# A change to a kernel

A Trainium2 kernel in raw Bass. Each change is traced through the code before it is run; then its result is given, and at the end why.

## The inputs

The reference program's inputs, by name, type and shape:

~~~text
x: float32 [16, 64, 256]
ctx_2048: float32 [16, 64, 256]
g_xattn: float32 [1]
g_ffn: float32 [1]
L0_xattn_ln_w: float32 [256]
L0_xattn_ln_b: float32 [256]
L0_xattn_wq: float32 [2048, 256]
L0_xattn_wq_scale: float32 []
L0_xattn_q_in_scale: float32 [256]
L0_xattn_wqx: float32 [2048, 256]
L0_xattn_wqx_scale: float32 []
L0_xattn_qx_in_scale: float32 [256]
L0_xattn_wk: float32 [1024, 256]
L0_xattn_wk_scale: float32 []
L0_xattn_k_in_scale: float32 [256]
L0_xattn_wv: float32 [1024, 256]
L0_xattn_wv_scale: float32 []
L0_xattn_v_in_scale: float32 [256]
L0_xattn_w_kv_x: float32 [2048, 256]
L0_xattn_qln_w: float32 [128]
L0_xattn_qln_b: float32 [128]
L0_xattn_kln_w: float32 [128]
L0_xattn_kln_b: float32 [128]
L0_xattn_qxln_w: float32 [128]
L0_xattn_qxln_b: float32 [128]
L0_xattn_kxln_w: float32 [128]
L0_xattn_kxln_b: float32 [128]
L0_xattn_wproj: float32 [256, 4096]
L0_xattn_proj_w_scale: float32 []
L0_xattn_proj_in_scale: float32 []
L0_xattn_proj_smooth: float32 [4096]
L0_ffn_router_w: float32 [16, 256]
L0_ffn_router_bias: float32 [16]
L0_ffn_Wu: float32 [16, 256, 128]
L0_ffn_Wg: float32 [16, 256, 128]
L0_ffn_Wd: float32 [16, 128, 256]
L0_ffn_Su: float32 [1, 256, 256]
L0_ffn_Sg: float32 [1, 256, 256]
L0_ffn_Sd: float32 [1, 256, 256]
~~~

## The kernel

This version passes the check below. Parts that the changes do not touch are left out, as marked.

~~~python
from contextlib import ExitStack
import numpy as np
import concourse.bass as bass
from concourse import mybir
F32 = mybir.dt.float32
F16 = mybir.dt.float16
BF16 = mybir.dt.bfloat16
U16 = mybir.dt.uint16
U32 = mybir.dt.uint32
ALU = mybir.AluOpType
ACT = mybir.ActivationFunctionType
AX = mybir.AxisListType
P = 128
NB, S, H = 16, 64, 256
TOK = NB * S
NT = TOK // P
HC = H // P
D = 128
NH, G = 16, 8
NE, TOPK, FE = 16, 2, 128
NSH = 2
NX = NE + NSH
EPS = 1e-5
FP8_MAX = 448.0
SCORE_SCALE = 1.0 / float(np.sqrt(D))
WKV_SCALE = 64.0
WF_SCALE = 16.0
NROW = 3 * NE + 1
COL = {}
# ... lines 30 to 34 left out
    COL[_name] = (_n, _n + _w)
    _n += _w
NCOL = _n
BANKS = [("k", 0), ("q", 0), ("q", 1), ("v", 0),
         ("k", 1), ("q", 2), ("q", 3), ("v", 1),
# ... lines 40 to 45 stand in the diff
    eng.wait_ge(sem, value)
def live(n, back):
    return not isinstance(n, int) or 0 <= n - back < 4 * NT
def run_steps(eng, step, between={}):
# ... lines 50 to 53 left out
            step(t, c)
# ... lines 55 to 61 stand in the diff
            return ctx.enter_context(nc.sbuf_tensor(name, shape, dt))
        def bank(name):
            return ctx.enter_context(nc.psum_tensor(name, [P, 512], F32))
        def sem(name):
            return ctx.enter_context(nc.semaphore(name))
        NU = 4
        NHT = NT // 2
        XW = 4 * HC * P
        proj_ps = [bank("proj_ps0"), bank("proj_ps1")]
        headT_ps = bank("headT_ps")
        probT_ps = bank("probT_ps")
        score_ps = bank("score_ps")
        pv_ps = [bank("pv_ps0"), bank("pv_ps1")]
        out_ps = bank("out_ps")
        wide_ps = [score_ps, out_ps, pv_ps[0], pv_ps[1]]
        xs = sb("xs", [P, NT * H], F32)
# ... lines 78 to 91 stand in the diff
        xn = rot[:, 0:4, :].rearrange("p a b -> p (a b)")
        xT = sb("xT", [P, HC, TOK], F32)
        xin = sb("xin", [P, XW], BF16)
        xpr = sb("xpr", [P, XW], F32)
# ... lines 96 to 102 stand in the diff
        reg1 = sb("reg1", [P, 2048], F32)
        reg2 = sb("reg2", [P, 2048], F32)
        prob = [reg1[:, 512 * i:512 * i + 512] for i in range(2)]
        probn = [reg1[:, 1024 + 512 * i:1536 + 512 * i] for i in range(2)]
        ctx_st = reg2[:, :]
# ... lines 108 to 115 stand in the diff
        ys = sb("ys", [P, 1024], F16)
        mx = sb("mx", [P, 8], F32)
        sm = sb("sm", [P, 8], F32)
# ... lines 119 to 136 stand in the diff
        tmv = sb("tmv", [P, NT, 2], F32)
        tw = sb("tw", [P, 8, NT], F32)
# ... lines 139 to 148 left out
        ht = [wkv_stage[:, 1024 + 512 * i:1536 + 512 * i] for i in range(2)]
        hf = [XHf[:, 4096 + 1024 * i:5120 + 1024 * i].bitcast(F32) for i in range(2)]
# ... lines 151 to 157 stand in the diff
        rws = tail[:, 1728:1760].rearrange("p (c e) -> p c e", c=HC)
        NTE = NT * NE
        ctxhf, ctxlf = [a[:, :, :].rearrange("p c t -> p (c t)").bitcast(F32) for a in (ctxh, ctxl)]
        rt = [ctxhf[:, NTE * i:NTE * (i + 1)].rearrange("p (t e) -> p t e", t=NT) for i in range(8)]
        m8 = ctxlf[:, 0:64].rearrange("p (t k) -> p t k", t=NT)
        i8 = ctxlf[:, 64:128].bitcast(U32).rearrange("p (t k) -> p t k", t=NT)
# ... lines 164 to 169 stand in the diff
        ld_x = [sem("ld_x0"), sem("ld_x1")]
        ld_cols = sem("ld_cols")
# ... lines 172 to 177 stand in the diff
        prep_done = sem("prep_done")
# ... lines 179 to 187 left out
        xclip_done = sem("xclip_done")
        xabs_done = sem("xabs_done")
# ... lines 190 to 202 stand in the diff
        achain = sem("achain")
        var_done = sem("var_done")
        log_done = sem("log_done")
        root_done = sem("root_done")
        nchain = sem("nchain")
# ... lines 208 to 214 stand in the diff
        score_done = sem("score_done")
# ... lines 216 to 220 left out
        probn_done = sem("probn_done")
        prob_hi = sem("prob_hi")
# ... lines 223 to 231 stand in the diff
        abs_done = sem("abs_done")
# ... lines 233 to 266 left out
        def _(sp):
# ... lines 268 to 271 left out
            sp.wait_ge(ld_w["k"], 16)
# ... lines 273 to 280 stand in the diff
                ge(sp, we_hi, n - 1)
                sp.dma_start(wst[par], wffn[bass.ds(e, 1), :, :].rearrange("a p n -> p (a n)")
                             if not isinstance(e, int) else wffn[e, :, :]).then_inc(we_ld[par], 16)
# ... lines 284 to 291 left out
            for t in range(NT):
                sp.wait_ge(y_ready, t + 1)
                sp.dma_start(out[t * P:(t + 1) * P, :], yo[t]).then_inc(stored, 16)
# ... lines 295 to 324 stand in the diff
                                 ctxh[:, :, :].rearrange("p c t -> p (c t)"), ALU.subtract)\
                  .then_inc(ctx_ready, 1)
            gp.wait_ge(prep_done, 1)
            def chained(sem, ins, count):
                ins.then_inc(sem, 1)
                gp.wait_ge(sem, count)
# ... lines 331 to 403 stand in the diff
                gp.dma_start(rws, rwT.rearrange("(c p) e -> p c e", p=P)).then_inc(ld_tail, 16)
            run_steps(gp, step, {NU * NT: load_tail})
            def low(n, j):
                gp.wait_ge(hid_hi, n + 1)
                ge(gp, down_done, n - 3)
                gp.tensor_tensor(hl[j % 4], hf[j % 2], hh[j % 4], ALU.subtract).then_inc(hid_lo, 1)
# ... lines 410 to 414 left out
        @block.scalar
# ... lines 416 to 421 stand in the diff
            act.activation(th[:, :], colv[:, a:a + 2], ACT.Tanh).then_inc(tanh_done, 1)
            act.preload_act_table_set("natural_log_exp_and_others")
            def root(n, src, mid, dst):
                act.wait_ge(ln_in, n + 1)
# ... lines 426 to 459 stand in the diff
                act.wait_ge(log_done, n + 1)
                act.activation(r0[:, :], vl[:, :], ACT.Exp, scale=-0.5).then_inc(root_done, 1)
            def norm_bank0(n, c):
# ... lines 463 to 474 stand in the diff
                    dst = kT[:, c % 2, :, :]
                act.activation(dst, headT_ps[:, :].rearrange("p (h t) -> p h t", h=4), ACT.Identity,
                               scale=col(kind + "w"), bias=col(kind + "b")).then_inc(headT_evac, 1)
            def expo(w, s):
# ... lines 479 to 491 stand in the diff
                if proj:
# ... lines 493 to 497 left out
                if proj:
                    evacuate(n, c, 1)
# ... lines 500 to 521 stand in the diff
                act.activation(zh[:, c, dst], z_ps[half][c][:, :], ACT.Copy)
                act.activation(zT[:, c, dst], z_ps[half][c][:, :], ACT.Copy).then_inc(z_evac, 1)
# ... lines 524 to 530 left out
            def split_hi(n, j):
                act.wait_ge(we_ld[j % 2], 16 * (n // 2 + 1) if isinstance(n, int) else 8 * (n - j % 2) + 16)
# ... lines 533 to 560 left out
            for j in range(4):
# ... lines 562 to 568 stand in the diff
                for j in range(NHT):
                    t = NHT * half + j
                    mm = pe.transpose(wide_ps[k][:, j * P:(j + 1) * P],
                                      xn[:, t * H + c * P:t * H + c * P + P], idf[:, :])
                mm.then_inc(xT_done, 1)
# ... lines 574 to 604 stand in the diff
            def head_transposes(n, c, i):
                pe.wait_ge((norm0_done, norm1_done, norm2_done)[i], n + 1)
                ge(pe, headT_evac, 3 * n + i)
                for h in range(4):
                    if i > 0:
                        dst = headT_ps[:, :].rearrange("p (g b h s) -> p g b h s", g=2, b=2, h=2)\
# ... lines 611 to 614 left out
                mm.then_inc(headT_done, 1)
            def scores(w, s):
                pe.wait_ge(headT_evac, 3 * w + 3)
                ge(pe, sub_done, w)
                for g in range(4):
                    for b in range(2):
                        mm = pe.matmul(score_ps[:, (2 * g + b) * S:(2 * g + b + 1) * S], qT[:, s, 2 * g + b, :],
# ... lines 622 to 636 stand in the diff
                    for b in range(2):
# ... lines 638 to 644 left out
                mm.then_inc(pv_done, 1)
            def output(w, u, tile):
# ... lines 647 to 649 left out
                for h in range(8):
                    mm = pe.matmul(out_ps[:, 0:H], catq[u % 2][:, h * P:(h + 1) * P], wp[:, 8 * u + h, :],
                                   start=(u == 0 and h == 0), stop=(u == NU - 1 and h == 7))
                mm.then_inc(op_done, 1)
# ... lines 654 to 660 stand in the diff
                    pe.wait_ge(z_evac, HC * half + c)
                for j in range(NHT):
                    mm = pe.transpose(z_ps[half][c][:, j * P:(j + 1) * P],
                                      xn2[half][:, j * H + c * P:j * H + c * P + P], idf[:, :])
                mm.then_inc(z_done, 1)
            def router(half):
                pe.wait_ge(z_evac, HC * (half + 1))
# ... lines 668 to 675 left out
            def step(t, c):
# ... lines 677 to 698 left out
                if heads:
                    head_transposes(n - 1, before, 1)
# ... lines 701 to 710 stand in the diff
                for j in range(NHT):
                    mm = pe.transpose(cps[0:NROW, j * P:(j + 1) * P], cbt[:, NHT * half + j, 0:NROW], idb)
                mm.then_inc(combT_done, 1)
# ... lines 714 to 782 left out
        def _(ve):
            links = [0]
            def link(ins):
                links[0] += 1
                ins.then_inc(dchain, 1)
                ve.wait_ge(dchain, links[0])
# ... lines 789 to 803 left out
            a0, b0 = COL["in_k"][0], COL["in_qx"][1]
            ve.reciprocal(sinv[:, :], colv[:, a0:b0])
            a0, b0 = COL["smooth"]
            ve.reciprocal(smi[:, :], colv[:, a0:b0])
# ... lines 808 to 820 stand in the diff
            link(ve.tensor_scalar(gate[:, 2:3], gate[:, 0:1], col("s_pin"), None, ALU.mult))
            row_stats(0, NT, ld_x)
            var, mean = tmv[:, :, 1], tmv[:, :, 0]
            ve.tensor_scalar(tw[:, 0, :], var, EPS, None, ALU.add).then_inc(ln_in, 1)
# ... lines 825 to 829 left out
            ve.tensor_scalar(tw[:, 0, :], tw[:, 5, :], EPS, None, ALU.add).then_inc(ln_in, 1)
# ... lines 831 to 834 left out
            for t in range(NT):
                ins = ve.tensor_scalar(xn[:, t * H:(t + 1) * H], xs[:, t * H:(t + 1) * H],
# ... lines 837 to 844 stand in the diff
                ve.wait_ge(clip, n + 1)
                ve.tensor_scalar(ya[:, :].bitcast(U16), y.bitcast(U16), 0x7FFF, None,
                                 ALU.bitwise_and).then_inc(absolute, 1)
                ve.wait_ge(absolute, n + 1)
                ve.tensor_scalar(ym[:, :], ya[:, :], 128.0, 3.0, ALU.mult, ALU.max).then_inc(mag, 1)
                ve.wait_ge(mag, n + 1)
                ve.tensor_tensor(ys[:, :], y, ym[:, :], ALU.add).then_inc(big, 1)
                ve.wait_ge(big, n + 1)
                if wait_free:
                    wait_free()
# ... lines 855 to 887 stand in the diff
                ve.tensor_reduce(mx[:, :], s3, AX.X, ALU.max).then_inc(max_done, 1)
                ve.wait_ge(max_done, w + 1)
                ge(ve, probn_done, w - 1)
                ve.tensor_tensor(prob[s].rearrange("p (g t) -> p g t", t=S), s3,
                                 mx[:, :].unsqueeze(2).to_broadcast([P, 8, S]),
                                 ALU.subtract).then_inc(sub_done, 1)
            def softmax_sum(w, s):
                ve.wait_ge(exp_done, w + 1)
                ve.tensor_reduce(sm[:, :], prob[s].rearrange("p (g t) -> p g t", t=S), AX.X,
                                 ALU.add).then_inc(sum_done, 1)
                ve.wait_ge(sum_done, w + 1)
                ve.reciprocal(rinv[:, s, :], sm[:, :]).then_inc(rinv_done, 1)
            def over_smooth(w, u):
# ... lines 901 to 907 left out
                ins.then_inc(y_done, 1)
# ... lines 909 to 912 left out
            def residual(t):
                ve.wait_ge(op_done, NU * (t + 1))
                xt = xs[:, bass.ds(t * H, H)]
                ve.scalar_tensor_tensor(xt, out_ps[:, 0:H], gate[:, 2:3], xt, ALU.mult, ALU.add)\
                  .then_inc(res_done, 1)
# ... lines 918 to 928 stand in the diff
                if proj:
                    stats(n, c, 0)
                    stats(n, c, 1)
# ... lines 932 to 937 stand in the diff
                    residual(t - 1)
# ... lines 939 to 949 stand in the diff
                row_stats(r.start, r.stop)
                ve.tensor_scalar(tw[:, 0, r], var[:, r], EPS, None, ALU.add).then_inc(ln_in, 1)
            def rows_scale(half):
                r = slice(NHT * half, NHT * half + NHT)
                ve.wait_ge(ln_root, 3 + half)
# ... lines 955 to 962 stand in the diff
                                           tw[:, 2, t:t + 1], tn[:, 1, t:t + 1], ALU.mult, ALU.add)
                ins.then_inc(xn_done, 1)
            def z_low(half, c):
                sl = slice(half * 512, half * 512 + 512)
                ve.wait_ge(z_evac, HC * half + c + 1)
                ve.tensor_tensor(zl[:, c, sl], zT[:, c, sl], zh[:, c, sl], ALU.subtract).then_inc(zl_done, 1)
# ... lines 969 to 1076 left out
def kernel(**inputs):
# ... lines 1078 to 1080 left out
    at = {k[len("L0_xattn_"):]: a for k, a in v.items() if k.startswith("L0_xattn_")}
# ... lines 1082 to 1087 stand in the diff
        [per_row(at[k]) for k in ("ln_w", "ln_b", "k_in_scale", "q_in_scale", "v_in_scale", "qx_in_scale",
# ... lines 1089 to 1092 left out
    rowc = np.concatenate([np.broadcast_to(ff["router_bias"][None, :], (P, NE)),
                           np.broadcast_to(np.arange(NE, dtype=np.float32)[None, :], (P, NE))], axis=1)
    sel = np.zeros((NROW, NX, P), np.float32)
# ... lines 1096 to 1101 left out
    wffn = np.concatenate([up(ff["Wu"], ff["Su"]), up(ff["Wg"], ff["Sg"]),
# ... lines 1103 to 1111 stand in the diff
    for name, a in arrays.items():
        a = np.ascontiguousarray(a)
        feed["in_" + name] = a
        args.append(nc.dram_tensor("in_" + name, a.shape, mybir.dt.from_np(a.dtype), kind="ExternalInput").ap())
    args.append(nc.dram_tensor("out_y", (TOK, H), F32, kind="ExternalOutput").ap())
# ... lines 1117 to 1119 left out
~~~

## The check

Each version is built for the chip and then run in the instruction-level simulator with its race detector on. The run must end, and the outputs must be finite and agree with the reference within bounds. A version can fail by a data race, a semaphore race, a deadlock, NaN or inf, wrong values, a read of memory that it has not written, or a refusal by the build. The simulator fills memory that was never written with NaN and refuses most reads of bytes that still belong to an earlier tile. The race detector takes semaphore waits and drains, with what follows from them, as order. Queue order serves between TensorE's matmuls and transposes, except in the row-tile case below; on another engine it does not order a compute instruction's write after an earlier compute instruction's read, whatever the distance. It also counts as data races, when nothing orders them, two engines on one PSUM bank and 32-partition quadrant, reads included; two matmuls from different row tiles of one tiling mode into one bank and quadrant; and two Pool instructions in which different Q7 cores both read or both write the same 16 partitions, the cores being counted from each operand's start partition. A wait on an engine's compute instruction covers its earlier compute instructions. Most reads of SBUF or PSUM bytes last written under another tensor's name are refused, padding included.

## Change 1, to the kernel above

~~~diff
--- before.py
+++ after.py
@@ -40,6 +40,12 @@
          ("kx", 0), ("qx", 0), ("qx", 1), ("vx", 0),
          ("kx", 1), ("qx", 2), ("qx", 3), ("vx", 1)]
 XORDER = ("k", "q", "v", "qx")
+FOLDS = [(kind, b, c) for group in (BANKS[0:4], BANKS[4:8], BANKS[8:12], BANKS[12:16])
+         for kind, b in group for c in range(2)]
+NFOLD = len(FOLDS) // 4
+ON_PE = [0]
+for _kind, _b, _c in FOLDS:
+    ON_PE.append(ON_PE[-1] + (_kind != "vx"))
 def ge(eng, sem, value):
     if isinstance(value, int) and value <= 0:
         return
@@ -55,7 +61,7 @@
     for n in range(4 * (NT - 1), 4 * NT + 4):
         between.get(n, lambda: None)()
         step(n // 4, n % 4)
-def build(nc, x, cols, rowc, ident, sel, ctxT, wkvT, wqT, wkT, wvT, wqxT, wpT, rwT, wffn, out):
+def build(nc, x, cols, rowc, ident, cen, sel, ctxT, wkvN, wqN, wkN, wvN, wqxN, wpT, rwT, wffn, out):
     ctx = ExitStack()
     with ctx:
         def sb(name, shape, dt):
@@ -78,14 +84,23 @@
         colv = sb("colv", [P, NCOL], F32)
         rowv = sb("rowv", [P, 2 * NE], F32)
         idf = sb("idf", [P, P], F32)
-        XHf = sb("XH", [P, NT * XW], F16)
-        XLf = sb("XL", [P, NT * XW], F16)
+        cenf = sb("cenf", [P, P], F32)
+        cenb = sb("cenb", [P, P], BF16)
+        idb0 = sb("idb0", [P, P], BF16)
+        arena = sb("arena", [P, 32768], F16)
+        xq = arena[:, 0:NT * XW]
+        NW = {"k": G * D, "q": NH * D, "v": G * D, "qx": NH * D}
+        whi, wlo, o = {}, {}, NT * XW
+        for part in (whi, wlo):
+            for kind in XORDER:
+                part[kind] = arena[:, o:o + HC * NW[kind]].rearrange("p (c o) -> p c o", c=HC)
+                o += HC * NW[kind]
         ctxh = sb("ctxh", [P, HC, TOK], F16)
         ctxl = sb("ctxl", [P, HC, TOK], F16)
         wkvh = sb("wkvh", [P, HC, 2 * G * D], F16)
         wkvl = sb("wkvl", [P, HC, 2 * G * D], F16)
-        wb = {"q": sb("wq_sb", [P, HC, NH * D], BF16), "k": sb("wk_sb", [P, HC, G * D], BF16),
-              "v": sb("wv_sb", [P, HC, G * D], BF16), "qx": sb("wqx_sb", [P, HC, NH * D], BF16)}
+        XHf = arena[:, 0:8192]
+        XLf = arena[:, 8192:16384]
         wp = sb("wp_sb", [P, 2 * NH, H], BF16)
         rot = sb("rot", [P, 6, 512], F32)
         raw = [[rot[:, 3 * i + b, :] for b in range(3)] for i in range(2)]
@@ -96,7 +111,6 @@
         xn2 = [xpr[:, :], rot[:, 3:5, :].rearrange("p a b -> p (a b)")]
         qT = sb("qT", [P, 2, 8, P], F32)
         kT = sb("kT", [P, 2, 4, P], F32)
-        vf = sb("vf", [P, 2, 512], F32)
         vh = sb("vh", [P, NU, 512], F16)
         vl16 = sb("vl16", [P, NU, 512], F16)
         wkv_stage = sb("wkv_stage", [P, 4096], F32)
@@ -108,8 +122,13 @@
         probT = [reg2[:, 512 * i:512 * i + 512].bitcast(F16) for i in range(2)]
         catq = [reg2[:, 1024 + 512 * i:1536 + 512 * i].bitcast(BF16) for i in range(2)]
         wkv_st = wkv_stage[:, :]
-        probs = sb("probs", [P, 2, 1024], F16)
-        idh = sb("idh", [P, P], F16)
+        wpf = wp[:, :, :].rearrange("p h o -> p (h o)")
+        wraw = {"q": wpf[:, 0:4096], "qx": wpf[:, 4096:8192],
+                "k": kT[:, :, :, :].rearrange("p a h t -> p (a h t)").bitcast(BF16),
+                "v": qT[:, 0, :, :].rearrange("p h t -> p (h t)").bitcast(BF16)}
+        wraw = {k: a.rearrange("p (h i) -> p h i", i=H) for k, a in wraw.items()}
+        wraw["kx"] = wkv_stage[:, 0:2048].rearrange("p (h i) -> p h i", i=H)
+        vx_st = wkv_stage[:, 2048:4096].rearrange("p (c o) -> p c o", c=HC)
         yv = sb("yv", [P, 1024], BF16)
         ya = sb("ya", [P, 1024], BF16)
         ym = sb("ym", [P, 1024], F16)
@@ -119,18 +138,18 @@
         rinv = sb("rinv", [P, 2, 8], F32)
         NLH = 12
         st = sb("st", [P, NLH, 6], F32)
-        mean2 = sb("mean2", [P, NLH], F32)
-        vw = sb("vw", [P, 6, NLH], F32)
+        vw = sb("vw", [P, 3, NLH], F32)
         va = sb("va", [P, NLH], F32)
         vl = sb("vl", [P, NLH], F32)
         r0 = sb("r0", [P, NLH], F32)
-        nw = sb("nw", [P, 5, NLH], F32)
+        nw = sb("nw", [P, 2, NLH], F32)
         cw = sb("cw", [P, NLH], F32)
-        cb = sb("cb", [P, NLH], F32)
         sinv = sb("sinv", [P, 4 * HC], F32)
         smi = sb("smi", [P, 2 * NH], F32)
-        lnC = sb("lnC", [P, 6, 2, NLH], F32)
+        epsc = sb("epsc", [P, 2, NLH], F32)
         lnW = sb("lnW", [P, 2, NLH], F32)
+        lnI = sb("lnI", [P, 2, NLH], F32)
+        newt = sb("newt", [P, 2, NLH], F32)
         th = sb("th", [P, 2], F32)
         gate = sb("gate", [P, 3], F32)
         tst = sb("tst", [P, NT, 6], F32)
@@ -151,7 +170,7 @@
         hh = [XHf[:, 6144 + 512 * i:6656 + 512 * i] for i in range(NS)]
         hl = [reg1[:, 256 * i:256 * i + 256].bitcast(F16) for i in range(NS)]
         yo = [wkv_stage[:, 2048 + 256 * i:2304 + 256 * i] for i in range(NT)]
-        tail = wb["qx"][:, :, :].rearrange("p c o -> p (c o)").bitcast(F32)
+        tail = arena[:, 16384:20480].bitcast(F32)
         sel_sb = tail[0:NROW, 0:NX * P // 2].bitcast(BF16).rearrange("p (e m) -> p e m", e=NX)
         combT = tail[0:NROW, 1152:1664].bitcast(BF16)
         idb = tail[:, 1664:1728].bitcast(BF16)
@@ -164,6 +183,16 @@
         i8f = ctxlf[:, 128:192].rearrange("p (t k) -> p t k", t=NT)
         rs8 = ctxlf[:, 192:216].rearrange("p (a t) -> p a t", a=3)
         cbt = ctxlf[:, 256:256 + NT * 32].bitcast(BF16).rearrange("p (t e) -> p t e", t=NT)
+        def fold_bank(j):
+            return (headT_ps, probT_ps, pv_ps[0], pv_ps[1])[j % 2 + (2 if j >= NFOLD else 0)]
+        def fold_source(j):
+            kind, b, c = FOLDS[j]
+            o = slice(512 * b, 512 * b + 512)
+            if kind == "vx":
+                return vx_st[:, c, o], WKV_SCALE, [w[:, c, G * D + 512 * b:G * D + 512 * b + 512] for w in (wkvh, wkvl)]
+            if kind == "kx":
+                return fold_bank(j)[:, :], WKV_SCALE, [w[:, c, o] for w in (wkvh, wkvl)]
+            return fold_bank(j)[:, :], col("in_" + kind, c), [w[kind][:, c, o] for w in (whi, wlo)]
         def col(name, c=0):
             a = COL[name][0] + c
             return colv[:, a:a + 1]
@@ -172,6 +201,10 @@
         ld_small = sem("ld_small")
         ld_ctx = sem("ld_ctx")
         ld_wkv = sem("ld_wkv")
+        cen_done = sem("cen_done")
+        fold_done = sem("fold_done")
+        fold_hi = sem("fold_hi")
+        fold_lo = sem("fold_lo")
         ld_w = {k: sem("ld_w" + k) for k in ("k", "q", "v", "qx")}
         ld_wp = sem("ld_wp")
         ld_tail = sem("ld_tail")
@@ -190,13 +223,8 @@
         xmag_done = sem("xmag_done")
         xbig_done = sem("xbig_done")
         xgrid_done = sem("xgrid_done")
-        xpr_done = sem("xpr_done")
-        xhi_done = sem("xhi_done")
-        xs_ready = sem("xs_ready")
         ctx_hi = sem("ctx_hi")
         ctx_ready = sem("ctx_ready")
-        wkv_hi = sem("wkv_hi")
-        wkv_ready = sem("wkv_ready")
         proj_done = sem("proj_done")
         proj_evac = sem("proj_evac")
         bn_done = sem("bn_done")
@@ -208,7 +236,6 @@
         coef_done = sem("coef_done")
         norm0_done = sem("norm0_done")
         norm1_done = sem("norm1_done")
-        scale2_done = sem("scale2_done")
         norm2_done = sem("norm2_done")
         headT_done = sem("headT_done")
         headT_evac = sem("headT_evac")
@@ -223,9 +250,7 @@
         prob_lo = sem("prob_lo")
         v_hi = sem("v_hi")
         v_lo = sem("v_lo")
-        idh_done = sem("idh_done")
         probT_done = sem("probT_done")
-        probT_evac = sem("probT_evac")
         pv_done = sem("pv_done")
         y_done = sem("y_done")
         clip_done = sem("clip_done")
@@ -273,8 +298,7 @@
             sp.dma_start(ctx_st.rearrange("p (c t) -> p c t", c=HC),
                          ctxT.rearrange("(c p) t -> p c t", p=P)).then_inc(ld_ctx, 16)
             sp.wait_ge(ld_w["q"], 16)
-            sp.dma_start(wkv_st.rearrange("p (c t) -> p c t", c=HC),
-                         wkvT.rearrange("(c p) t -> p c t", p=P)).then_inc(ld_wkv, 16)
+            sp.dma_start(wkv_st, wkvN).then_inc(ld_wkv, 16)
             sp.wait_ge(proj_done, 4 * NU * NT)
             def load(e, n, par):
                 ge(sp, we_lo, n - 1)
@@ -295,30 +319,18 @@
             sp.wait_ge(stored, 16 * NT)
         @block.gpsimd
         def _(gp):
-            for k, w in (("k", wkT), ("q", wqT), ("v", wvT), ("qx", wqxT)):
-                gp.dma_start(wb[k][:, :, :], w.rearrange("(c p) o -> p c o", p=P)).then_inc(ld_w[k], 16)
-            gp.dma_start(wp[:, :, :], wpT.rearrange("(h p) o -> p h o", p=P)).then_inc(ld_wp, 16)
-            def tile_of(buf, T):
-                return buf[:, bass.ds(T * XW, XW)]
+            for k, w in (("k", wkN), ("q", wqN), ("v", wvN), ("qx", wqxN)):
+                gp.dma_start(wraw[k].rearrange("p h i -> p (h i)"), w).then_inc(ld_w[k], 16)
+            def load_output_weights():
+                gp.wait_ge(fold_done, ON_PE[4 * NFOLD])
+                gp.dma_start(wp[:, :, :], wpT.rearrange("(h p) o -> p h o", p=P)).then_inc(ld_wp, 16)
             def inputs_over_scale(T):
                 gp.wait_ge(xT_evac, 4)
-                ge(gp, xpr_done, T)
+                ge(gp, xgrid_done, T)
                 gp.tensor_tensor(xin[:, :].rearrange("p (j c t) -> p j c t", j=4, c=HC),
                                  xT[:, :, bass.ds(T * P, P)].unsqueeze(1).to_broadcast([P, 4, HC, P]),
                                  sinv[:, :].rearrange("p (j c) -> p j c", j=4).unsqueeze(3)
                                  .to_broadcast([P, 4, HC, P]), ALU.mult).then_inc(xin_done, 1)
-            def inputs_times_scale(T):
-                gp.wait_ge(xgrid_done, T + 1)
-                ge(gp, xs_ready, T)
-                a0 = COL["in_k"][0]
-                gp.tensor_tensor(xpr[:, :].rearrange("p (n t) -> p n t", t=P),
-                                 xin[:, :].rearrange("p (n t) -> p n t", t=P),
-                                 colv[:, a0:a0 + 4 * HC].unsqueeze(2).to_broadcast([P, 4 * HC, P]),
-                                 ALU.mult).then_inc(xpr_done, 1)
-            def inputs_low(T):
-                gp.wait_ge(xhi_done, T + 1)
-                gp.tensor_tensor(tile_of(XLf, T), xpr[:, :], tile_of(XHf, T),
-                                 ALU.subtract).then_inc(xs_ready, 1)
             def context_low():
                 gp.wait_ge(ctx_hi, 1)
                 gp.tensor_tensor(ctxl[:, :, :].rearrange("p c t -> p (c t)"), ctx_st,
@@ -331,73 +343,51 @@
             def variance(n, x):
                 gp.wait_ge(bn_done, n + 1)
                 ge(gp, coef_done, n)
-                even, odd = st[:, :, 1], st[:, :, 4]
-                gp.tensor_tensor(mean2[:, :], even, odd, ALU.add)
                 gp.tensor_tensor(vw[:, 0, :], st[:, :, 2], st[:, :, 5], ALU.add)
-                chained(achain, gp.tensor_tensor(vw[:, 1, :], even, odd, ALU.subtract), 4 * n + 1)
-                gp.tensor_tensor(vw[:, 3, :], vw[:, 0, :], lnC[:, 0, x, :], ALU.mult)
-                chained(achain, gp.tensor_tensor(vw[:, 2, :], vw[:, 1, :], vw[:, 1, :], ALU.mult), 4 * n + 2)
-                chained(achain, gp.tensor_tensor(vw[:, 4, :], vw[:, 2, :], lnC[:, 1, x, :], ALU.mult),
-                        4 * n + 3)
-                chained(achain, gp.tensor_tensor(vw[:, 5, :], vw[:, 3, :], vw[:, 4, :], ALU.add), 4 * n + 4)
-                gp.tensor_tensor(va[:, :], vw[:, 5, :], lnC[:, 2, x, :], ALU.add).then_inc(var_done, 1)
-            def coefficients(n, x):
+                chained(achain, gp.tensor_tensor(vw[:, 1, :], st[:, :, 1], st[:, :, 1], ALU.mult), 3 * n + 1)
+                gp.tensor_tensor(vw[:, 0, :], vw[:, 0, :], epsc[:, x, :], ALU.add)
+                chained(achain, gp.tensor_scalar(vw[:, 2, :], vw[:, 1, :], float(D), None, ALU.mult), 3 * n + 2)
+                gp.tensor_tensor(va[:, :], vw[:, 2, :], vw[:, 0, :], ALU.add).then_inc(var_done, 1)
+                gp.wait_ge(var_done, n + 1)
+                gp.tensor_tensor(vw[:, 1, :], va[:, :], newt[:, 0, :], ALU.mult).then_inc(achain, 1)
+            def coefficients(n):
+                gp.wait_ge(achain, 3 * n + 3)
                 gp.wait_ge(root_done, n + 1)
-                chained(nchain, gp.tensor_tensor(nw[:, 0, :], va[:, :], r0[:, :], ALU.mult), 5 * n + 1)
-                chained(nchain, gp.tensor_tensor(nw[:, 1, :], nw[:, 0, :], r0[:, :], ALU.mult), 5 * n + 2)
-                chained(nchain, gp.tensor_tensor(nw[:, 2, :], nw[:, 1, :], lnC[:, 3, x, :], ALU.mult),
-                        5 * n + 3)
-                gp.tensor_tensor(nw[:, 4, :], mean2[:, :], lnC[:, 5, x, :], ALU.mult)
-                chained(nchain, gp.tensor_tensor(nw[:, 3, :], nw[:, 2, :], lnC[:, 4, x, :], ALU.add),
-                        5 * n + 4)
+                chained(nchain, gp.tensor_tensor(nw[:, 0, :], vw[:, 1, :], r0[:, :], ALU.mult), 3 * n + 1)
+                chained(nchain, gp.tensor_tensor(nw[:, 1, :], nw[:, 0, :], r0[:, :], ALU.mult), 3 * n + 2)
+                chained(nchain, gp.tensor_tensor(nw[:, 0, :], nw[:, 1, :], newt[:, 1, :], ALU.add), 3 * n + 3)
                 ge(gp, norm0_done, n)
                 ge(gp, norm1_done, n)
                 ge(gp, norm2_done, n)
-                chained(nchain, gp.tensor_tensor(cw[:, :], nw[:, 3, :], r0[:, :], ALU.mult), 5 * n + 5)
-                gp.tensor_tensor(cb[:, :], nw[:, 4, :], cw[:, :], ALU.mult).then_inc(coef_done, 1)
-            def norm_bank2(n, c):
-                r = raw[c % 2][2].rearrange("p (h d) -> p h d", d=D)
+                gp.tensor_tensor(cw[:, :], nw[:, 0, :], r0[:, :], ALU.mult).then_inc(coef_done, 1)
+            def norm_bank(n, c, i):
+                r = raw[c % 2][i].rearrange("p (h d) -> p h d", d=D)
                 gp.wait_ge(coef_done, n + 1)
-                gp.tensor_tensor(r, r, cw[:, 8:12].unsqueeze(2).to_broadcast([P, 4, D]), ALU.mult)\
-                  .then_inc(scale2_done, 1)
-                gp.wait_ge(scale2_done, n + 1)
-                gp.tensor_tensor(r, r, cb[:, 8:12].unsqueeze(2).to_broadcast([P, 4, D]), ALU.add)\
-                  .then_inc(norm2_done, 1)
+                gp.tensor_tensor(r, r, cw[:, 4 * i:4 * i + 4].unsqueeze(2).to_broadcast([P, 4, D]), ALU.mult)\
+                  .then_inc((norm0_done, norm1_done, norm2_done)[i], 1)
             def normalise(w, s):
                 gp.wait_ge(rinv_done, w + 1)
-                ge(gp, prob_lo, w - 1)
+                ge(gp, probT_done, w - 1)
                 gp.tensor_tensor(probn[s].rearrange("p (g t) -> p g t", t=S),
                                  prob[s].rearrange("p (g t) -> p g t", t=S),
                                  rinv[:, s, :].unsqueeze(2).to_broadcast([P, 8, S]),
                                  ALU.mult).then_inc(probn_done, 1)
-            def prob_low(w, s):
-                gp.wait_ge(prob_hi, w + 1)
-                gp.tensor_tensor(probs[:, s, 512:1024], probn[s], probs[:, s, 0:512],
-                                 ALU.subtract).then_inc(prob_lo, 1)
-            def value_low(n, c):
-                gp.wait_ge(v_hi, n + 1)
-                gp.tensor_tensor(vl16[:, c, :], vf[:, c % 2, :], vh[:, c, :], ALU.subtract).then_inc(v_lo, 1)
-            def split_inputs(n, t, c):
-                if c == 0 and live(n, -NU):
-                    inputs_over_scale(t + 1)
-                if c == 1 and live(n, -NU):
-                    inputs_times_scale(t + 1)
-                if c == 2 and live(n, -NU):
-                    inputs_low(t + 1)
             def step(t, c):
                 n = NU * t + c
                 proj, attend = live(n, 0), live(n, 2)
                 if attend:
                     normalise(n - 2, c % 2)
-                    prob_low(n - 2, c % 2)
                 if proj:
                     variance(n, c // 2)
-                    value_low(n, c)
-                    coefficients(n, c // 2)
-                    split_inputs(n, t, c)
-                    norm_bank2(n, c)
+                    coefficients(n)
+                    norm_bank(n, c, 1)
+                    norm_bank(n, c, 2)
+                if c == 0 and live(n, -NU):
+                    inputs_over_scale(t + 1)
                 if isinstance(n, int) and n == 0:
                     context_low()
+                if isinstance(n, int) and n == 2:
+                    load_output_weights()
             def load_tail():
                 gp.wait_ge(proj_done, 4 * NU * NT)
                 gp.dma_start(tail[0:NROW, 0:NX * P // 2].bitcast(BF16), sel).then_inc(ld_tail, 16)
@@ -416,6 +406,7 @@
         def _(act):
             act.dma_start(colv[:, :], cols).then_inc(ld_cols, 16)
             act.dma_start(idf[:, :], ident).then_inc(ld_small, 16)
+            act.dma_start(cenf[:, :], cen).then_inc(ld_small, 16)
             act.dma_start(rowv[:, :], rowc).then_inc(ld_small, 16)
             act.wait_ge(ld_cols, 16)
             a = COL["g_x"][0]
@@ -426,34 +417,38 @@
                 act.activation(mid, src, ACT.Ln).then_inc(ln_mid, 1)
                 act.wait_ge(ln_mid, n + 1)
                 act.activation(dst, mid, ACT.Exp, scale=-0.5).then_inc(ln_root, 1)
+            act.wait_ge(ld_small, 48)
+            act.activation(cenb[:, :], cenf[:, :], ACT.Copy)
+            act.activation(idb0[:, :], idf[:, :], ACT.Copy).then_inc(cen_done, 1)
+            act.wait_ge(prep_done, 1)
             root(0, tw[:, 0, :], tw[:, 1, :], tw[:, 2, :])
             root(1, tw[:, 0, :], tw[:, 1, :], tw[:, 2, :])
+            def fold_high(j):
+                if FOLDS[j][0] == "vx":
+                    act.wait_ge(ld_wkv, 16)
+                else:
+                    act.wait_ge(fold_done, ON_PE[j + 1])
+                src, scale, (dst, _) = fold_source(j)
+                act.activation(dst, src, ACT.Copy, scale=scale).then_inc(fold_hi, 1)
+            for j in range(2):
+                fold_high(j)
             for k in range(4):
                 half, c = k // HC, k % HC
                 act.wait_ge(xT_done, k + 1)
                 act.activation(xT[:, c, half * 512:half * 512 + 512], wide_ps[k][:, :], ACT.Identity,
                                scale=col("lnw", c), bias=col("lnb", c)).then_inc(xT_evac, 1)
-            def context_weights_high():
-                act.wait_ge(ld_wkv, 16)
-                act.activation(wkvh[:, :, :].rearrange("p c t -> p (c t)"), wkv_st, ACT.Copy,
-                               scale=WKV_SCALE).then_inc(wkv_hi, 1)
-            def inputs_high(T):
-                act.wait_ge(xpr_done, T + 1)
-                act.activation(XHf[:, bass.ds(T * XW, XW)], xpr[:, :], ACT.Copy).then_inc(xhi_done, 1)
-            inputs_high(0)
+            for j in range(2, NFOLD):
+                fold_high(j)
             def evacuate(n, c, i):
                 act.wait_ge(proj_done, 4 * n + i + 1)
                 ge(act, headT_done, 3 * (n - 2) + i + 1)
                 act.activation(raw[c % 2][i], proj_ps[i % 2][:, :], ACT.Copy).then_inc(proj_evac, 1)
-            def evacuate_values(t, c):
+            def values_high(t, c):
                 n = NU * t + c
                 act.wait_ge(proj_done, 4 * n + 4)
-                ge(act, v_lo, n - 1)
+                ge(act, pv_done, n - 3)
                 scale = col("s_v") if c < 2 else 1.0 / WKV_SCALE
-                act.activation(vf[:, c % 2, :], proj_ps[1][:, :], ACT.Copy, scale=scale).then_inc(proj_evac, 1)
-                act.wait_ge(proj_evac, 4 * n + 4)
-                ge(act, pv_done, n - 3)
-                act.activation(vh[:, c, :], vf[:, c % 2, :], ACT.Copy).then_inc(v_hi, 1)
+                act.activation(vh[:, c, :], proj_ps[1][:, :], ACT.Copy, scale=scale).then_inc(v_hi, 1)
             def roots(n):
                 act.wait_ge(var_done, n + 1)
                 act.activation(vl[:, :], va[:, :], ACT.Ln).then_inc(log_done, 1)
@@ -463,12 +458,14 @@
                 act.wait_ge(coef_done, n + 1)
                 for h in range(4):
                     r = raw[c % 2][0][:, h * D:(h + 1) * D]
-                    ins = act.activation(r, r, ACT.Identity, scale=cw[:, h:h + 1], bias=cb[:, h:h + 1])
+                    ins = act.activation(r, r, ACT.Copy, scale=cw[:, h:h + 1])
                 ins.then_inc(norm0_done, 1)
             def heads_out(n, c, i):
                 kind, b = BANKS[4 * c + i]
                 act.wait_ge(headT_done, 3 * n + i + 1)
                 ge(act, score_done, n - 1)
+                if isinstance(n, int) and n == 0 and i == 0:
+                    act.wait_ge(fold_done, 2 * NFOLD)
                 if kind in ("q", "qx"):
                     dst = qT[:, c % 2, 4 * (b % 2):4 * (b % 2) + 4, :]
                 else:
@@ -479,13 +476,9 @@
                 act.wait_ge(sub_done, w + 1)
                 act.activation(prob[s], prob[s], ACT.Exp, scale=SCORE_SCALE).then_inc(exp_done, 1)
             def prob_high(w, s):
-                act.wait_ge(probn_done, w + 1)
-                ge(act, probT_done, w - 1)
-                act.activation(probs[:, s, 0:512], probn[s], ACT.Copy).then_inc(prob_hi, 1)
-            def prob_out(w, s):
                 act.wait_ge(probT_done, w + 1)
                 ge(act, pv_done, w - 1)
-                act.activation(probT[s].bitcast(F32), probT_ps[:, :], ACT.Copy).then_inc(probT_evac, 1)
+                act.activation(probT[s][:, 0:512], probT_ps[:, :], ACT.Copy).then_inc(prob_hi, 1)
             def step(t, c):
                 n, before = NU * t + c, (c - 1) % NU
                 proj, heads, attend = live(n, 0), live(n, 1), live(n, 2)
@@ -500,22 +493,19 @@
                     evacuate(n, c, 2)
                 if heads:
                     heads_out(n - 1, before, 0)
-                if attend:
-                    prob_high(n - 2, c % 2)
+                if proj:
+                    roots(n)
                 if heads:
                     heads_out(n - 1, before, 1)
                 if proj:
-                    evacuate_values(t, c)
+                    values_high(t, c)
                 if heads:
                     heads_out(n - 1, before, 2)
                 if attend:
-                    prob_out(n - 2, c % 2)
-                if proj:
-                    roots(n)
-                if isinstance(n, int) and n == 0:
-                    context_weights_high()
-                if proj and c == 2 and live(n, -NU):
-                    inputs_high(t + 1)
+                    prob_high(n - 2, c % 2)
+                if isinstance(n, int) and n < 3:
+                    for j in range(NFOLD * (n + 1), NFOLD * (n + 2)):
+                        fold_high(j)
             def z_out(half, c):
                 act.wait_ge(z_done, HC * half + c + 1)
                 dst = slice(half * 512, half * 512 + 512)
@@ -562,7 +552,21 @@
                 expert(2 * NX - 4 + j, j, ahead=(j == 0))
         @block.tensor
         def _(pe):
-            pe.wait_ge(ld_small, 32)
+            def fold(j):
+                kind, b, c = FOLDS[j]
+                if kind == "vx":
+                    return
+                ge(pe, fold_lo, j - 1)
+                pe.wait_ge(ld_wkv if kind == "kx" else ld_w[kind], 16)
+                m = cenf if kind == "kx" else idb0 if kind == "v" else cenb
+                for h in range(4):
+                    mm = pe.matmul(fold_bank(j)[:, h * D:(h + 1) * D],
+                                   wraw[kind][:, 4 * b + h, c * P:c * P + P], m[:, :], start=True, stop=True)
+                mm.then_inc(fold_done, 1)
+            pe.wait_ge(ld_small, 48)
+            pe.wait_ge(cen_done, 1)
+            for j in range(2):
+                fold(j)
             for k in range(4):
                 half, c = k // HC, k % HC
                 pe.wait_ge(xn_done, half + 1)
@@ -574,31 +578,31 @@
             def project(t, c, i):
                 kind, b = BANKS[4 * c + i]
                 n = NU * t + c
-                ge(pe, proj_evac, 4 * n + i - 1)
+                if i == 1:
+                    ge(pe, v_lo, n)
+                else:
+                    ge(pe, proj_evac, 3 * n + (0, 0, 1, 2)[i])
                 ps = proj_ps[i % 2][:, :]
                 first = isinstance(t, int) and t == 0
+                if first:
+                    pe.wait_ge(fold_lo, FOLDS.index((kind, b, 1)) + 1)
+                k = 0
                 if kind in ("kx", "vx"):
                     if first:
                         pe.wait_ge(ctx_ready, 1)
-                        pe.wait_ge(wkv_ready, 1)
                     o = (G * D if kind == "vx" else 0) + 512 * b
-                    parts = [(ctxh, wkvh), (ctxh, wkvl), (ctxl, wkvh)]
-                    k = 0
-                    for a, w in parts:
+                    for a, w in ((ctxh, wkvh), (ctxh, wkvl), (ctxl, wkvh)):
                         for ch in range(HC):
                             lhs = a[:, ch, bass.ds(t * P, P)]
                             mm = pe.matmul(ps, lhs, w[:, ch, o:o + 512], start=(k == 0), stop=(k == 5))
                             k += 1
                 else:
                     j = XORDER.index(kind)
-                    pe.wait_ge(xs_ready, t + 1)
-                    if first:
-                        pe.wait_ge(ld_w[kind], 16)
-                    k = 0
-                    for a in (XHf, XLf):
-                        for ch in range(HC):
-                            lhs = a[:, bass.ds(t * XW + (j * HC + ch) * P, P)]
-                            mm = pe.matmul(ps, lhs, wb[kind][:, ch, 512 * b:512 * b + 512],
+                    pe.wait_ge(xgrid_done, t + 1)
+                    for ch in range(HC):
+                        lhs = xq[:, bass.ds(t * XW + (j * HC + ch) * P, P)]
+                        for w in (whi, wlo):
+                            mm = pe.matmul(ps, lhs, w[kind][:, ch, 512 * b:512 * b + 512],
                                            start=(k == 0), stop=(k == 3))
                             k += 1
                 mm.then_inc(proj_done, 1)
@@ -622,15 +626,16 @@
                                        kT[:, s, g, b * S:(b + 1) * S], start=True, stop=True)
                 mm.then_inc(score_done, 1)
             def prob_transposes(w, s):
-                pe.wait_ge(prob_lo, w + 1)
-                ge(pe, probT_evac, w)
-                ps = probT_ps[:, :].bitcast(F16)
-                for g in range(8):
-                    mm = pe.transpose(ps[:, g * P:(g + 1) * P], probs[:, s, g * P:(g + 1) * P], idh[:, :])
+                pe.wait_ge(probn_done, w + 1)
+                ge(pe, prob_lo, w)
+                for g in range(4):
+                    mm = pe.transpose(probT_ps[:, g * P:(g + 1) * P], probn[s][:, g * P:(g + 1) * P], idf[:, :])
                 mm.then_inc(probT_done, 1)
             def values(w, u):
-                pe.wait_ge(probT_evac, w + 1)
+                pe.wait_ge(prob_lo, w + 1)
                 pe.wait_ge(v_lo, w + 1)
+                if isinstance(w, int) and w == 0:
+                    pe.wait_ge(fold_lo, 4 * NFOLD)
                 ge(pe, y_done, w)
                 pT = probT[u % 2]
                 for g in range(4):
@@ -654,7 +659,8 @@
             def z_transposes(half, c):
                 pe.wait_ge(xn_done, 3 + half)
                 if half == 0 and c == 0:
-                    pe.wait_ge(proj_evac, 4 * NU * NT)
+                    pe.wait_ge(proj_evac, 3 * NU * NT)
+                    pe.wait_ge(v_lo, NU * NT)
                 if half == 1 and c == 0:
                     pe.wait_ge(res_done, NT)
                 if half == 1:
@@ -701,10 +707,14 @@
                     head_transposes(n - 1, before, 2)
                 if attend:
                     prob_transposes(n - 2, c % 2)
+                if isinstance(n, int) and n < 3:
+                    for j in range(NFOLD * (n + 1), NFOLD * (n + 2)):
+                        fold(j)
                 if isinstance(n, int) and n == NU - 1:
                     pe.wait_ge(ld_wp, 16)
+            for j in range(2, NFOLD):
+                fold(j)
             pe.wait_ge(xT_evac, 4)
-            pe.wait_ge(idh_done, 1)
             def comb_transposes(half):
                 pe.wait_ge(comb_done, half + 1)
                 cps = combT_ps[half][:, :].bitcast(BF16)
@@ -808,13 +818,13 @@
             for x, h0, h1, scale in ((0, 0, 4, "s_k"), (0, 4, NLH, "s_q"), (1, 4, NLH, "s_qx")):
                 ve.tensor_copy(lnW[:, x, h0:h1], col(scale).to_broadcast([P, h1 - h0]))
             link(ve.memset(lnW[:, 1, 0:4], 1.0 / WKV_SCALE))
-            ve.memset(lnC[:, 2, :, :], EPS)
-            ve.memset(lnC[:, 5, :, :], -0.5)
-            link(ve.tensor_scalar(lnC[:, 0, :, :], lnW[:, :, :], 1.0 / D, None, ALU.mult))
-            link(ve.tensor_tensor(lnC[:, 0, :, :], lnC[:, 0, :, :], lnW[:, :, :], ALU.mult))
-            ve.tensor_scalar(lnC[:, 1, :, :], lnC[:, 0, :, :], D / 4.0, None, ALU.mult)
-            ve.tensor_scalar(lnC[:, 3, :, :], lnW[:, :, :], -0.5, None, ALU.mult)
-            ve.tensor_scalar(lnC[:, 4, :, :], lnW[:, :, :], 1.5, None, ALU.mult).then_inc(prep_done, 1)
+            ve.memset(newt[:, 0, :], -0.5)
+            ve.memset(newt[:, 1, :], 1.5)
+            link(ve.reciprocal(lnI[:, :, :], lnW[:, :, :]))
+            link(ve.tensor_tensor(lnI[:, :, :], lnI[:, :, :], lnI[:, :, :], ALU.mult))
+            ve.tensor_scalar(epsc[:, :, :], lnI[:, :, :], D * EPS, None, ALU.mult)
+            a0, b0 = COL["qw"][0], COL["kxw"][1]
+            ve.tensor_scalar(colv[:, a0:b0], colv[:, a0:b0], float(np.sqrt(D)), None, ALU.mult).then_inc(prep_done, 1)
             ve.wait_ge(tanh_done, 1)
             ve.tensor_scalar(gate[:, 0:1], th[:, 0:1], col("s_proj"), None, ALU.mult)
             link(ve.tensor_scalar(gate[:, 1:2], th[:, 1:2], 1.0 / WF_SCALE, None, ALU.mult))
@@ -837,8 +847,12 @@
                                        tn[:, 0, t:t + 1], tn[:, 1, t:t + 1], ALU.mult, ALU.add)
                 if t % NHT == NHT - 1:
                     ins.then_inc(xn_done, 1)
-            ve.wait_ge(ld_small, 32)
-            ve.tensor_copy(idh[:, :], idf[:, :]).then_inc(idh_done, 1)
+            def fold_low(j):
+                ve.wait_ge(fold_hi, j + 1)
+                src, scale, (high, low) = fold_source(j)
+                ve.scalar_tensor_tensor(low, src, scale, high, ALU.mult, ALU.subtract).then_inc(fold_lo, 1)
+            for j in range(2):
+                fold_low(j)
             def to_grid(y, q, sems, n, wait_free=None):
                 clip, absolute, mag, big, grid = sems
                 ve.tensor_scalar(y, y, FP8_MAX, -FP8_MAX, ALU.min, ALU.max).then_inc(clip, 1)
@@ -855,33 +869,31 @@
                 ve.tensor_tensor(q, ys[:, :], ym[:, :], ALU.subtract).then_inc(grid, 1)
             def inputs_to_grid(T):
                 ve.wait_ge(xin_done, T + 1)
-                to_grid(xin[:, :], xin[:, :], (xclip_done, xabs_done, xmag_done, xbig_done, xgrid_done), T)
+                to_grid(xin[:, :], xq[:, bass.ds(T * XW, XW)], (xclip_done, xabs_done, xmag_done, xbig_done, xgrid_done), T)
             in3 = xin[:, :].rearrange("p (j c t) -> p j c t", j=4, c=HC)
             ve.wait_ge(xT_evac, HC)
             ve.tensor_tensor(in3, xT[:, :, 0:P].unsqueeze(1).to_broadcast([P, 4, HC, P]),
                              sinv[:, :].rearrange("p (j c) -> p j c", j=4).unsqueeze(3)
                              .to_broadcast([P, 4, HC, P]), ALU.mult).then_inc(xin_done, 1)
             inputs_to_grid(0)
-            ve.wait_ge(xgrid_done, 1)
-            a0 = COL["in_k"][0]
-            ve.tensor_tensor(xpr[:, :].rearrange("p (n t) -> p n t", t=P),
-                             xin[:, :].rearrange("p (n t) -> p n t", t=P),
-                             colv[:, a0:a0 + 4 * HC].unsqueeze(2).to_broadcast([P, 4 * HC, P]),
-                             ALU.mult).then_inc(xpr_done, 1)
-            ve.wait_ge(xhi_done, 1)
-            ve.tensor_tensor(XLf[:, 0:XW], xpr[:, :], XHf[:, 0:XW], ALU.subtract).then_inc(xs_ready, 1)
+            for j in range(2, NFOLD):
+                fold_low(j)
             def stats(n, c, i):
-                ve.wait_ge(proj_evac, 4 * n + i + 1)
+                ve.wait_ge(proj_evac, 3 * n + i + 1)
                 for h in range(4):
                     ins = ve.bn_stats(st[:, 4 * i + h, :], raw[c % 2][i][:, h * D:(h + 1) * D])
                 if i == 2:
                     ins.then_inc(bn_done, 1)
-            def norm_bank1(n, c):
-                ve.wait_ge(coef_done, n + 1)
-                for h in range(4):
-                    r, k = raw[c % 2][1][:, h * D:(h + 1) * D], 4 + h
-                    ins = ve.tensor_scalar(r, r, cw[:, k:k + 1], cb[:, k:k + 1], ALU.mult, ALU.add)
-                ins.then_inc(norm1_done, 1)
+            def prob_low(w, s):
+                ve.wait_ge(prob_hi, w + 1)
+                ve.tensor_tensor(probT[s][:, 512:1024], probT_ps[:, :], probT[s][:, 0:512],
+                                 ALU.subtract).then_inc(prob_lo, 1)
+            def values_low(t, c):
+                n = NU * t + c
+                ve.wait_ge(v_hi, n + 1)
+                scale = col("s_v") if c < 2 else 1.0 / WKV_SCALE
+                ve.scalar_tensor_tensor(vl16[:, c, :], proj_ps[1][:, :], scale, vh[:, c, :], ALU.mult,
+                                        ALU.subtract).then_inc(v_lo, 1)
             def softmax_in(w, s):
                 s3 = score_ps[:, :].rearrange("p (g t) -> p g t", t=S)
                 ve.wait_ge(score_done, w + 1)
@@ -918,11 +930,10 @@
             def step(t, c):
                 n, before = NU * t + c, (c - 1) % NU
                 proj, heads, attend = live(n, 0), live(n, 1), live(n, 2)
+                if live(n, 3):
+                    prob_low(n - 3, (c - 3) % 2)
                 if attend:
                     softmax_in(n - 2, c % 2)
-                if heads:
-                    norm_bank1(n - 1, before)
-                if attend:
                     softmax_sum(n - 2, c % 2)
                 if live(n, 3):
                     over_smooth(n - 3, (c - 3) % NU)
@@ -932,6 +943,8 @@
                     stats(n, c, 2)
                 if live(n, 3):
                     quantise(n - 3, (c - 3) % NU)
+                if proj:
+                    values_low(t, c)
                 if proj and c == 1 and live(n, -NU):
                     inputs_to_grid(t + 1)
                 if c == 3 and live(n, NU):
@@ -939,11 +952,9 @@
                 if isinstance(n, int) and n == 0:
                     ve.wait_ge(ld_ctx, 16)
                     ve.tensor_copy(ctxh[:, :, :].rearrange("p c t -> p (c t)"), ctx_st).then_inc(ctx_hi, 1)
-                if isinstance(n, int) and n == 1:
-                    ve.wait_ge(wkv_hi, 1)
-                    ve.scalar_tensor_tensor(wkvl[:, :, :].rearrange("p c t -> p (c t)"), wkv_st, WKV_SCALE,
-                                            wkvh[:, :, :].rearrange("p c t -> p (c t)"), ALU.mult,
-                                            ALU.subtract).then_inc(wkv_ready, 1)
+                if isinstance(n, int) and n < 3:
+                    for j in range(NFOLD * (n + 1), NFOLD * (n + 2)):
+                        fold_low(j)
             def rows_in(half):
                 r = slice(NHT * half, NHT * half + NHT)
                 ve.wait_ge(res_done, NHT * (half + 1))
@@ -955,8 +966,6 @@
                 newton(tw[:, 2, r], tw[:, 0, r], tw[:, 4, r], tw[:, 5, r])
                 link(ve.scalar_tensor_tensor(tn[:, 1, r], mean[:, r], -1.0, tw[:, 2, r], ALU.mult, ALU.mult))
             def rows_out(half):
-                if half == 0:
-                    ve.wait_ge(xs_ready, NT)
                 for j in range(NHT):
                     t = NHT * half + j
                     ins = ve.tensor_scalar(xn2[half][:, j * H:(j + 1) * H], xs[:, t * H:(t + 1) * H],
@@ -1082,6 +1091,10 @@
     ff = {k[len("L0_ffn_"):]: a for k, a in v.items() if k.startswith("L0_ffn_")}
     def per_row(a):
         return np.ascontiguousarray(a.reshape(-1, P).T)
+    def by_head(w):
+        return w.reshape(-1, D, H).transpose(1, 0, 2).reshape(D, -1)
+    def by_chunk(w):
+        return w.reshape(HC, P, -1).transpose(1, 0, 2).reshape(P, -1)
     def everywhere(a):
         return np.broadcast_to(a.reshape(1, 1), (P, 1))
     cols = np.concatenate(
@@ -1103,9 +1116,11 @@
                            np.concatenate([ff["Wd"], ff["Sd"][0].reshape(NSH, FE, H)], axis=0)], axis=2)
     arrays = {
         "x": v["x"].reshape(TOK, H), "cols": cols, "rowc": rowc, "ident": np.eye(P, dtype=np.float32),
+        "cen": np.eye(P, dtype=np.float32) - np.float32(1.0 / D),
         "sel": sel.reshape(NROW, NX * P), "ctxT": v["ctx_2048"].reshape(TOK, H).T,
-        "wkvT": at["w_kv_x"].T, "wqT": at["wq"].T, "wkT": at["wk"].T, "wvT": at["wv"].T,
-        "wqxT": at["wqx"].T, "wpT": at["wproj"].T, "rwT": ff["router_w"].T, "wffn": wffn,
+        "wkvN": np.concatenate([by_head(at["w_kv_x"][:G * D]), by_chunk(at["w_kv_x"][G * D:].T)], axis=1),
+        "wqN": by_head(at["wq"]), "wkN": by_head(at["wk"]), "wvN": by_head(at["wv"]),
+        "wqxN": by_head(at["wqx"]), "wpT": at["wproj"].T, "rwT": ff["router_w"].T, "wffn": wffn,
     }
     nc = bacc.Bacc("TRN2", target_bir_lowering=False, num_devices=1)
     feed, args = {}, []
~~~

### Trace

1. Hunks in order.
- FOLDS has 32 entries, NFOLD = 8, and ON_PE is a prefix count without "vx".
- build takes cen and by-head weights.
- arena (32768 F16) replaces XH, XL and wb. cenf, cenb and idb0 are new; vf, probs and idh go.
- wraw aliases wp, kT, qT[:,0] and wkv_stage.
- The LN buffers change (epsc, newt, lnI), and tail moves into arena.
- fold_bank and fold_source appear, with semaphores cen_done and fold_done/hi/lo.
- Pool loses the input split, gains norm bank 1, and loads wp late.
- ACT gains fold_high, values_high and an earlier roots.
- PE gains fold, one-part inputs and F32 probability transposes.
- DVE gains fold_low, prob_low and values_low, and loses norm_bank1.
- The host side adds by_head, by_chunk and cen.

2. Sizes. XW = 1024, so xq is 0:8192. The high weights take 2·(1024+2048+1024+2048) = 12288, ending at 20480; the low ones end at 32768, exactly arena. High qx lies at 16384:20480, which tail reuses after `gp.wait_ge(proj_done, 4 * NU * NT)`. wraw k is 8·256 = 2048 BF16 in kT's 1024 F32, v is the same in qT[:,0], and q and qx are 4096 each in wp's 8192. All fit.
Space growth: +8192 −4096 −4096 −256 +512 +256 +256 = +768 for the large ones. The LN ones: lnC −576, mean2 and cb −96, vw and nw −288, epsc, lnI and newt +288. Net is about +96 bytes. The visible buffers sum near 200 KiB against about 208 usable. No space trouble shows.

3. Fold arithmetic. lhsT is [d, i chunk] and rhs is I − 1/128, giving [i, d'] centred over d, at column h·128 + d'. The values 127/128 and 1/128 are exact in BF16. kx is F32 by F32 with cenf, and v uses idb0. Operand kinds match. start=True on four column ranges of one bank is harmless, since each is a single matmul.

4. Fold banks. j < 8 alternates headT_ps and probT_ps; later j alternates pv_ps. Could PE overwrite bank j−2 before DVE has read it? `ge(pe, fold_lo, j - 1)` means fold_low(j−2) finished, and that waited `fold_hi, j + 1`, so ACT is finished too. ACT and DVE never share a bank: fold_high(j) needs fold(j), which is after fold_low(j−2). For j = 24 after the vx pair 22 and 23, the wait is 23; the last PE user of pv_ps[0] was 20, covered. ON_PE[32] = 28 matches 28 PE increments. fold(8) writes wide_ps[2], and `pe.wait_ge(xT_evac, 4)` precedes the loop.

5. Handover of banks. The first head transposes into headT_ps come in step 1, after project's wait of index("v",0,1)+1 = 8 on fold_lo. probT_ps follows in step 2. pv_ps in values(0) waits `fold_lo, 4 * NFOLD` = 32. Ordered.

6. Handover of raw weights. kT and qT are written by heads_out(0) behind `act.wait_ge(fold_done, 2 * NFOLD)`: 16 folds hold all of k and v. wp is reloaded behind fold_done 28. Does Pool block there for ever? Folds 24 to 31 close PE, ACT and DVE step 2, and what they need from Pool, such as normalise(0), variance(2) and the norms of n = 1, is all issued before that wait. PE waits for ld_wp only at the end of step 3. No cycle.

7. Start-up order. ACT waits ld_small 48 (three DMAs), then prep_done, which DVE signals before it waits tanh_done; tanh was already issued. PE folds 0 and 1 need cen_done and ld_w. fold(4) needs fold_lo 3, after inputs_to_grid(0), which needs xT_evac 2, and PE has already issued those transposes. It advances. DVE's own ld_small wait is gone; rowv is still covered through PE's wait, fold_done, fold_hi and DVE.

8. Projection semaphores. proj_evac is now three per n. For i = 0 the wait is 3n (bank 0, last i = 2 of n−1); i = 1 waits v_lo n; i = 2 waits 3n+1; i = 3 waits 3n+2. With n = 5: 15, 5, 16, 17, each the last reader. stats uses 3n+i+1, and the end waits are 96 and 32. vh is guarded by pv_done n−3 (values(n−4)), and vl16 comes after v_hi.

9. Removed norm_bank1: it waited for coef_done n on DVE before stats(n) rewrote st. Does Pool's read in variance(n−1) now race? ACT's step n−1 holds roots(n−1), with `act.wait_ge(var_done, n + 1)`, meaning var_done ≥ n. evacuate(n) is issued after it, and stats(n) waits on that evacuation. var_done n covers Pool's st reads. The order holds by this longer path.

10. Pool chain. achain gets 3n+1, 3n+2 and 3n+3; nchain gets 3n+1..3n+3. vw1 is rewritten after the 3n+2 wait that covers its reader. nw0 is rewritten after 3n+2. cw is rewritten after norm0, norm1 and norm2 reach n. va at n+1 follows root_done n+1 and achain 3n+3. No open pair.

11. Does moving roots(n) ahead of heads_out(n−1,1) lock? It needs bn_done n+1, thus stats(n,2), whose evacuations ACT has issued. DVE before it needs exp_done n−1 and pv_done n−2. values(n−3) needs prob_low at DVE's step start, fed by ACT's previous step. The placement of expo and of values in the left-out lines is unseen, but nothing printed conflicts.

12. Numbers. With centred halves, odd mean = −even mean, so D·var = M2e + M2o + 128·me². Adding D·EPS/W² and taking the root gives W/(√D·√(W²var+EPS)), and √D is put into the head weights. newt gives −0.5 and 1.5. `colv[:, a0:b0]` from "qw" to "kxw" must hold weights only; the column order is in left-out lines. ACT and Pool wait for prep_done before using them.

13. Probabilities. The F32 transposes write four 128-column blocks, and probT holds hi 512 and lo 512 as before. PE waits `ge(pe, prob_lo, w)`. probn is rewritten after probT_done w−1. probT aliases ctx_st, whose Pool read ended before ctx_ready, waited on in project at n = 2 ahead of prob_transposes(0).

14. Inputs. xq takes FP8-grid values up to 448, exact in F16. xin is rewritten after xgrid_done T. ya and ym reuse follows a clip wait that covers the final subtract. rows_out's lost wait guarded xpr, which nobody else touches now. zh and zl in arena follow z_transposes, which wait for every projection.

15. Weighing. No fault was found in the printed lines. The riskiest access is stats rewriting st without coef_done, closed by `act.wait_ge(var_done, n + 1)` in roots. What remains is the unseen order of the colv columns and the unseen step lines. The forecast is a pass.

Verdict before the run: it passes the check (chance of passing: 82 in 100).

### Result

The version passed the check. It also gave the right result on a Trainium2 chip.

## Why change 1 passed

A near version failed with a data race:

~~~text
RaceCondition: Single-core race (core 0)
READ(vw) without proper synchronization with prior op WRITE(vw) which is Pool instruction #15, but this READ is only synchronized with Pool instructions through #14.
Prior Instruction I-150 :  PL TensorTensor wait:S[var_done]>=1 out=[dt.float32@vw_set+12:[[36, 128], [1, 12]]] in=[dt.float32@va_set:[[12, 128], [1, 12]], dt.float32@newt_set:[[24, 128], [1, 12]]] op=AluOpType.mult 
Current Instruction I-152 :  PL TensorTensor wait:S[root_done]>=1 out=[dt.float32@nw_set:[[24, 128], [1, 12]]] in=[dt.float32@vw_set+12:[[36, 128], [1, 12]], dt.float32@r0_set:[[12, 128], [1, 12]]] op=AluOpType.mult  update:S[nchain]++1
~~~

From that version to this one:

~~~diff
--- before.py
+++ after.py
@@ -345,11 +345,12 @@
                 ge(gp, coef_done, n)
                 gp.tensor_tensor(vw[:, 0, :], st[:, :, 2], st[:, :, 5], ALU.add)
-                chained(achain, gp.tensor_tensor(vw[:, 1, :], st[:, :, 1], st[:, :, 1], ALU.mult), 2 * n + 1)
+                chained(achain, gp.tensor_tensor(vw[:, 1, :], st[:, :, 1], st[:, :, 1], ALU.mult), 3 * n + 1)
                 gp.tensor_tensor(vw[:, 0, :], vw[:, 0, :], epsc[:, x, :], ALU.add)
-                chained(achain, gp.tensor_scalar(vw[:, 2, :], vw[:, 1, :], float(D), None, ALU.mult), 2 * n + 2)
+                chained(achain, gp.tensor_scalar(vw[:, 2, :], vw[:, 1, :], float(D), None, ALU.mult), 3 * n + 2)
                 gp.tensor_tensor(va[:, :], vw[:, 2, :], vw[:, 0, :], ALU.add).then_inc(var_done, 1)
                 gp.wait_ge(var_done, n + 1)
-                gp.tensor_tensor(vw[:, 1, :], va[:, :], newt[:, 0, :], ALU.mult)
+                gp.tensor_tensor(vw[:, 1, :], va[:, :], newt[:, 0, :], ALU.mult).then_inc(achain, 1)
             def coefficients(n):
+                gp.wait_ge(achain, 3 * n + 3)
                 gp.wait_ge(root_done, n + 1)
                 chained(nchain, gp.tensor_tensor(nw[:, 0, :], vw[:, 1, :], r0[:, :], ALU.mult), 3 * n + 1)
~~~

The easiest place to break is the new Pool chain around `vw[:, 1, :]`. The half-step product `gp.tensor_tensor(vw[:, 1, :], va[:, :], newt[:, 0, :], ALU.mult)` is issued after `var_done`, and `coefficients` reads it in the next Pool product.

In the near version that write signalled nothing. The reader waited on `root_done`, which leads back through ACT to `var_done`, incremented by the `va` add just before the product. The message shows exactly this: the write is Pool instruction #15 (I-150), and the read I-152 is synchronized only through #14, which by code order is likely that `va` add.

The rule that a Pool write needs a wait or an explicit drain before the next Pool read of those bytes comes from the check's description; the message shows this pair without one. The GPSIMD page likewise denies a barrier between consecutive Pool instructions, though its stale-read case is partitions written by a different core.

The passing version adds `.then_inc(achain, 1)` to the product and `gp.wait_ge(achain, 3 * n + 3)` before its reader. With three increments per pass, the earlier waits become `3 * n + 1` and `3 * n + 2`. For n = 0 they are 1, 2, 3, and for n = 1 they are 4, 5, 6, so each value names one product.

Whether the near version gives wrong values on a chip is not run.

The trace in hindsight. The forecast was right. Step 10 is the deciding one: it counts achain at 3n+1, 3n+2 and 3n+3 and ends with "No open pair". It never quotes `gp.wait_ge(achain, 3 * n + 3)` or asks who orders the vw1 product before its read in `coefficients`, which is the pair the near version lost. Step 15 ranked the `st` rewrite as riskiest instead; step 9 closes that one soundly through `roots`.

Recounted: 28 PE folds, end waits 96 and 32, +96 bytes.

Steps 11 and 12 left doubts on left-out lines: the placement of `expo` and `values`, and the column order from "qw" to "kxw". The pass settles both as far as the check tests them. Step 2's near-200 KiB total covered visible buffers, and the build accepted the space.

To carry over. When a Pool result is reused by a later Pool instruction, check that the writing instruction itself, or a later Pool compute instruction, increments a semaphore that the reader waits on, or that an explicit drain stands between, since a wait reached through an earlier Pool instruction does not cover it; then renumber the chain's other waits for an added increment.
